# A change to a kernel

A Trainium2 kernel in raw Bass. Each change is traced through the code before it is run; then its result is given, and at the end why.

## The inputs

From the reference program:

~~~python
kernel_name = 'mk_perceiver_d1_seqx_r4_82c844'
~~~

The reference program's inputs, by name, type and shape:

~~~text
x: float32 [1, 256, 512]
ctx_2048: float32 [1, 4096, 512]
L0_xattn_Wq: float32 [512, 512]
L0_xattn_bq: float32 [512]
L0_xattn_Wkv: float32 [512, 1024]
L0_xattn_bkv: float32 [1024]
L0_xattn_Wp: float32 [512, 512]
L0_xattn_bp: float32 [512]
L0_attn_W_D_Q: float32 [512, 384]
L0_attn_W_U_Q: float32 [384, 2048]
L0_attn_W_Q_R: float32 [384, 1024]
L0_attn_W_D_KV: float32 [512, 128]
L0_attn_W_U_K: float32 [128, 2048]
L0_attn_W_K_R: float32 [512, 1024]
L0_attn_W_U_V: float32 [128, 2048]
L0_attn_W_O: float32 [2048, 512]
L0_ffn_w_gate: float32 [2048, 512]
L0_ffn_w_up: float32 [2048, 512]
L0_ffn_w_down: float32 [512, 2048]
~~~

## The kernel

This version passes the check below. Parts that the changes do not touch are left out, as marked.

~~~python
from contextlib import ExitStack
import math
import numpy as np
import concourse.bass as bass
from concourse import mybir
F32 = mybir.dt.float32
BF16 = mybir.dt.bfloat16
I32 = mybir.dt.int32
ALU = mybir.AluOpType
ACT = mybir.ActivationFunctionType
AX = mybir.AxisListType.X
P = 128
D = 512
N = 256
QT = N // P
M = 4096
KC = D // P
H, HD = 16, 32
G = 4
HG = H // G
# ... lines 21 to 26 left out
MAGIC = 12582912.0
EPS = 1e-5
LN255 = math.log(255.0)
BY_DVE = (0,)
NH, DH, DR = 16, 128, 64
DCQ, DCV = 384, 128
QC = DCQ // P
I = 2048
IB = I // P
def build(nc, x, ctxT, wkv, bkvT, wq, bq, wp, bp, wdq, wuq, wqr, wdkv, wuk, wkr, wuv, wo,
          wg, wu, wd, ident, identb, rotate, cosT, sinT, had, out):
    with ExitStack() as es:
        sk_dram = nc.dram_tensor("key_scales", [G, P, P], F32).ap()
# ... lines 40 to 42 left out
        def at(off, shape, dt=F32):
            n = int(np.prod(shape)) * (2 if dt == BF16 else 4)
            ap = arena[:, off // 4:(off + n) // 4]
            if dt != F32:
                ap = ap.bitcast(dt)
            if len(shape) == 2:
                ap = ap.rearrange("p (a b) -> p a b", a=shape[0])
            elif len(shape) == 3:
                ap = ap.rearrange("p (a b c) -> p a b c", a=shape[0], b=shape[1])
            return ap
# ... lines 53 to 57 left out
        o_ctx = place(4 * KC * M)
        o_v32 = place(4 * M)
        o_skb = place(3 * 4 * M // 2)
        o_sc = place(2 * 4 * M)
        o_p = place(2 * M)
# ... lines 63 to 117 left out
        ps = es.enter_context(nc.psum_tensor("ps", [P, 8, 512], F32))
        def sem(name):
            return es.enter_context(nc.semaphore(name))
        ld_ctx = [sem(f"ld_ctx{j}") for j in range(STEPS)]
        ld_wkv = [sem("ld_wk"), sem("ld_wv")]
        ld_x, ld_wq, ld_const, ld_bq = sem("ld_x"), sem("ld_wq"), sem("ld_const"), sem("ld_bq")
        ld_skb = [sem(f"ld_skb{b}") for b in range(3)]
        st_sk = sem("st_sk")
        chain = sem("dve_chain")
        achain = sem("act_chain")
        s_std, s_xn, s_xnT, s_xnTe, s_q, s_qb, s_qT, s_qTe = (sem(n) for n in (
            "std_done", "xn_done", "xnT_psum", "xnT_sbuf", "q_psum", "qb_done", "qT_psum", "qT_sbuf"))
        s_var = sem("var_done")
        kmax, kscale, kinvs = sem("k_max"), sem("k_scale"), sem("k_inverse")
        kproj, kevac, kx, kxu, kbr, kbt, kbe = (sem(n) for n in (
            "k_projected", "k_evacuated", "k_turned", "k_scaled", "k_rounded", "k_back", "k_stored"))
        vscale, vunit, kunit = sem("v_scales"), sem("v_units"), sem("k_units")
        vproj, vevac, vabs, vint, vtr, vst = (sem(n) for n in (
            "v_projected", "v_evacuated", "v_absmax", "v_rounded", "v_turned", "v_stored"))
        skt, sktE = sem("sk_turned"), sem("sk_evacuated")
        scs, scu, mf, eb, ex, pr = (sem(n) for n in (
            "scores_psum", "scores_scaled", "max_done", "exp_bias", "exp_done", "p_rounded"))
        rt, ri = sem("sum_done"), sem("sum_inverse")
        tp, tdve, tact, pv, pvu = (sem(n) for n in (
            "p_turned", "pT_by_dve", "pT_by_act", "pv_psum", "pv_used"))
        off = o_ctx
        mla = {}
        for name, shape in (("dq", [KC, DCQ]), ("dkv", [KC, DCV]), ("kr", [KC, NH * DR]), ("qr", [QC, NH * DR]),
                            ("uk", [NH * DH]), ("uq", [QC, NH * DH]), ("uv", [NH * DH])):
            mla[name] = at(off, shape)
            off += 4 * int(np.prod(shape))
        assert off <= o_skb
# ... lines 150 to 157 stand in the diff
        oTx = at(o_skb + 14336, [G, N])
        xn2 = at(o_skb + 18432, [QT, D])
        xnT2 = at(o_skb + 22528, [KC, N])
        qccT = at(o_skb + 26624, [4, N])
        cos_sb = at(o_skb + 30720, [N])
        sin_sb = at(o_skb + 31744, [N])
        wo_sb = at(o_skb, [NH, D])
        tt = [at(o_skb, [QT, I]), at(o_skb + 16384, [QT, I])]
        rest = o_skb + 32768
        e2 = at(rest, [2, QT, N])
        pT2 = at(rest + 4096, [2, QT, N])
        rtmp = at(rest + 8192, [2, N])
        rot_sb = at(rest + 10240, [P])
        ones = at(rest + 10752, [P])
# ... lines 172 to 182 stand in the diff
        qrT = at(o_p + 49152, [NH // 2, N])
        krT = at(o_p + 57344, [NH // 2, N])
        assert o_p + 65536 <= o_oall
# ... lines 186 to 194 stand in the diff
        wsum = small([12])
        wmean = small([3])
        winv = small([3])
# ... lines 198 to 206 stand in the diff
            "scores2", "bias2", "exp2", "p2_scaled", "p2_turned", "p2_stored", "av2", "av2_stored", "wo2_done"))
# ... lines 208 to 217 stand in the diff
        def jobs():
            x_of = lambda k: xnT2[:, k, :]
            q_of = lambda k: qccT[:, k, :]
            c_of = lambda k: qccT[:, QC, :]
            col = lambda name: (lambda k, m: mla[name][:, k, m * P:(m + 1) * P])
            out = [(qccT[:, 0:2, :], [(lambda k, m=m: mla["dq"][:, k, m * P:(m + 1) * P], x_of, KC) for m in (0, 1)]),
                   (qccT[:, 2:4, :], [(lambda k: mla["dq"][:, k, 2 * P:3 * P], x_of, KC),
                                      (lambda k: mla["dkv"][:, k, :], x_of, KC)])]
            out += pairs(krT, col("kr"), x_of, KC, NH // 2)
            out += pairs(qrT, col("qr"), q_of, QC, NH // 2)
            out += pairs(kbT, lambda k, m: mla["uk"][:, m * P:(m + 1) * P], c_of, 1, NH)
            out += pairs(qbT, col("uq"), q_of, QC, NH)
# ... lines 230 to 235 left out
        JOBS = jobs()
        NJ = len(JOBS)
        KR0, QR0, UK0, UQ0, V0 = 2, 6, 10, 18, 26
        NROPE = NH // 2
        need_w = {0: ["dq"], 1: ["dkv"], KR0: ["kr"], QR0: ["qr"], UK0: ["uk"], UQ0: ["uq"], V0: ["uv"]}
# ... lines 241 to 246 left out
        def skb_half(h, half):
            return 2 * h + half
        @block.sync
        def _(sp):
            sp.dma_start(x_sb, x.rearrange("(t p) d -> p t d", p=P)).then_inc(ld_x, 16)
            sp.dma_start(id32[:, :], ident).then_inc(ld_const, 16)
            sp.dma_start(idb[:, :], identb).then_inc(ld_const, 16)
            sp.dma_start(bkv_sb[:, :], bkvT).then_inc(ld_const, 16)
            sp.dma_start(bq_sb, bq.partition_broadcast(P)).then_inc(ld_bq, 16)
            sp.dma_start(wkv_sb[:, 0], wkv[:, 0, 0]).then_inc(ld_wkv[0], 16)
            for j in range(STEPS):
                if j == 1:
                    sp.dma_start(wq_sb, wq).then_inc(ld_wq, 16)
                sp.dma_start(ctx_sb[:, :, j * TOK:(j + 1) * TOK],
                             ctxT.rearrange("(k p) t -> p k t", p=P)[:, :, j * TOK:(j + 1) * TOK]
                             ).then_inc(ld_ctx[j], 16)
            sp.dma_start(wkv_sb[:, 1], wkv[:, 0, 1]).then_inc(ld_wkv[1], 16)
            for g in range(G):
                if g + 1 < G:
                    sp.wait_ge(kproj, STEPS * (g + 1))
                    sp.dma_start(wkv_sb[:, 0], wkv[:, g + 1, 0]).then_inc(ld_wkv[0], 16)
                sp.wait_ge(sktE, g + 1)
                sp.dma_start(sk_dram[g], skT[:, :]).then_inc(st_sk, 16)
                sp.wait_ge(st_sk, 16 * (g + 1))
                for hh in range(HG):
                    for half in range(2):
                        n = skb_half(HG * g + hh, half)
                        if n >= 3:
                            h3, f3 = (n - 3) // 2, (n - 3) % 2
                            sp.wait_ge(scu, NCH * (2 * h3 + 1) + 2 * f3 + 2)
                        src = sk_dram[g].rearrange("(h t) p -> h (t p)", h=HG)[
                            hh:hh + 1, half * (M // 2):(half + 1) * (M // 2)]
                        sp.dma_start(skb[:, n % 3], src.partition_broadcast(P)).then_inc(ld_skb[n % 3], 16)
                    if hh == 0 and g + 1 < G:
                        sp.wait_ge(vproj, STEPS * (g + 1))
                        sp.dma_start(wkv_sb[:, 1], wkv[:, g + 1, 1]).then_inc(ld_wkv[1], 16)
            sp.wait_ge(vproj, STEPS * G)
# ... lines 284 to 296 stand in the diff
            sp.wait_ge(st_out, 16 * QT)
        def proj_bank(n):
            return 4 if n < 2 * STEPS and n % 2 else 7
        def turn_bank(n):
            return 3 if n < STEPS and n % 2 else 5
# ... lines 302 to 304 left out
        def _(pe):
# ... lines 306 to 310 left out
            def turn_latents():
                for t in range(QT):
                    pe.wait_ge(s_xn, t + 1)
                    for k in range(KC):
                        last = pe.transpose(ps[:, t, k * P:(k + 1) * P], xn[:, t, k * P:(k + 1) * P], id32[:, :])
                    last.then_inc(s_xnT, 1)
            def project_queries():
                pe.wait_ge(ld_wq, 16)
                pe.wait_ge(s_xnTe, QT)
                for t in range(QT):
                    for k in range(KC):
                        last = pe.matmul(ps[:, t, :], xnT[:, k, t * P:(t + 1) * P], wq_sb[:, k, :],
                                         start=(k == 0), stop=(k == KC - 1))
# ... lines 324 to 486 left out
                                     start=(g == 0), stop=(g == G - 1))
                last.then_inc(oxp, 1)
            for t in range(QT):
                pe.wait_ge(s_xn, QT + t + 1)
                for k in range(KC):
# ... lines 492 to 519 stand in the diff
                if h >= 2:
                    pe.wait_ge(ex2, h - 1)
                a = DR * (h % 2)
                for t in range(QT):
                    o = ps[:, h % 2, t * N:(t + 1) * N]
                    q = slice(t * P, (t + 1) * P)
                    pe.matmul(o, qbT[:, h, q], kbT[:, h, :], start=True, stop=False)
                    last = pe.matmul(o, qrT[a:a + DR, h // 2, q], krT[a:a + DR, h // 2, :], start=False, stop=True)
                last.then_inc(sc2, 1)
            def turn2(h):
# ... lines 530 to 532 left out
                for kt in range(QT):
                    for t in range(QT):
                        last = pe.transpose(ps[:, 2 + h % 2, kt * N + t * P:kt * N + (t + 1) * P],
                                            e2[:, h % 2, t, kt * P:(kt + 1) * P], id32[:, :])
                last.then_inc(pt2, 1)
            def values2(h):
                pe.wait_ge(pe2, h + 1)
                if h >= 2:
                    pe.wait_ge(as2, h - 1)
# ... lines 542 to 560 stand in the diff
                if 0 <= i - 1 < NH:
                    turn2(i - 1)
                if 0 <= i - 2 < NH:
                    values2(i - 2)
                if 0 <= i - 3 < NH:
                    project2(i - 3)
            pe.wait_ge(ld_const, 64)
            for t in range(QT):
                pe.wait_ge(xis, t + 1)
                for k in range(KC):
# ... lines 571 to 585 stand in the diff
                pe.wait_ge(ue, n + 1)
                if n >= 2:
                    pe.wait_ge(ye, n - 1)
                for b in range(4):
                    last = pe.matmul(ps[:, 6 + n % 2, b * P:(b + 1) * P], uT[:, n % 2, b, :], had_sb,
                                     start=True, stop=True)
                last.then_inc(hp, 1)
            def down(t):
                pe.wait_ge(tie, 2 * t + 2)
                if t == 0:
                    pe.wait_ge(wdr, 4)
                for b in range(IB):
                    last = pe.matmul(ps[:, 2 + t, :], tiT[:, b, t * P:(t + 1) * P],
# ... lines 599 to 606 stand in the diff
                        last = pe.transpose(ps[:, half, :].bitcast(BF16)[:, b * P:(b + 1) * P],
# ... lines 608 to 614 stand in the diff
                    for b in range(4):
                        a = ((n % 4) * 4 + b) * P
                        last = pe.transpose(ps[:, 4 + n % 2, b * P:(b + 1) * P], tt[0][:, t, a:a + P], id32[:, :])
                    last.then_inc(ut, 1)
# ... lines 619 to 629 stand in the diff
        @block.vector
        def _(dve):
            linked = [0]
            def link(ins):
                linked[0] += 1
                ins.then_inc(chain, 1)
                dve.wait_ge(chain, linked[0])
            def round_to(dst, src, mark):
                dve.tensor_scalar(dst, src, MAGIC, -MAGIC, ALU.add, ALU.add).then_inc(mark, 1)
            def layernorm(src, dst, n):
                for t in range(QT):
                    link(dve.bn_stats(stats[:, t, :], src[:, t, :]))
                    link(dve.bn_aggr(mv[:, t, :], stats[:, t, :]))
                dve.tensor_scalar(rstd[:, :], mv[:, :, 1], EPS, None, ALU.add).then_inc(s_var, 1)
                dve.wait_ge(s_std, n + 1)
                link(dve.reciprocal(rstd[:, :], rstd[:, :]))
                for t in range(QT):
                    dve.tensor_scalar(dst[:, t, :], src[:, t, :], mv[:, t, 0:1], rstd[:, t:t + 1],
                                      ALU.subtract, ALU.mult).then_inc(s_xn, 1)
            def round_queries():
                dve.wait_ge(ld_bq, 16)
                for t in range(QT):
                    hs = slice(t * H, (t + 1) * H)
                    dve.wait_ge(s_q, t + 1)
                    link(dve.tensor_tensor(q32[:, t, :], ps[:, t, :], bq_sb, ALU.add))
                    link(dve.tensor_scalar(q32[:, t, :], q32[:, t, :], HD ** -0.5, None, ALU.mult))
                    heads = q32[:, t, :].rearrange("p (h d) -> p h d", h=H)
                    link(dve.tensor_reduce(qmax[:, hs], heads, AX, ALU.max, apply_absolute_value=True))
                    link(dve.tensor_scalar(sq[:, hs], qmax[:, hs], 1.0 / 127.0, 1e-8, ALU.mult, ALU.max))
                    link(dve.reciprocal(qinv[:, hs], sq[:, hs]))
                    link(dve.tensor_scalar(nsq[:, hs], sq[:, hs], -1.0, None, ALU.mult))
                    link(dve.tensor_tensor(heads, heads, qinv[:, hs].unsqueeze(2).broadcast_to([P, H, HD]),
                                           ALU.mult))
# ... lines 663 to 667 left out
            def key_max(g, j):
# ... lines 669 to 674 left out
                dve.tensor_reduce(scale_place(j), turned_keys(n), AX, ALU.max,
                                  apply_absolute_value=True).then_inc(kmax, 1)
# ... lines 677 to 682 left out
            def key_inverse(g, j):
# ... lines 684 to 686 left out
                dve.reciprocal(kinv[:, :].rearrange("p (t h) -> p t h", t=4), scale_place(j)).then_inc(kinvs, 1)
            def key_units(g, j):
# ... lines 689 to 692 left out
                dve.tensor_tensor(k32[:, n % 2, :].rearrange("p (a d) -> p a d", d=HD), turned_keys(n),
                                  kinv[:, :].unsqueeze(2).broadcast_to([P, H, HD]), ALU.mult).then_inc(kxu, 1)
            def max_values(g, j):
# ... lines 696 to 698 left out
                link(dve.tensor_reduce(vmax[:, j:j + 1], v32[:, j * TOK:(j + 1) * TOK], AX, ALU.max,
                                       apply_absolute_value=True))
                if j == STEPS - 1:
                    link(dve.tensor_reduce(sv[:, g:g + 1], vmax[:, :], AX, ALU.max))
                    link(dve.tensor_scalar(sv[:, g:g + 1], sv[:, g:g + 1], 1.0 / 127.0, 1e-8, ALU.mult, ALU.max))
                    dve.reciprocal(vinv[:, g:g + 1], sv[:, g:g + 1]).then_inc(vscale, 1)
            def scale_scores(u, c):
                h, n = u // QT, u * NCH + c
                half = skb_half(h, c // 2)
                dve.wait_ge(ld_skb[half % 3], 16 * (half // 3 + 1))
# ... lines 709 to 719 left out
            def score_max(u):
                dve.wait_ge(scu, (u + 1) * NCH)
                dve.tensor_reduce(mfin[:, u % 2:u % 2 + 1], smax[:, u % 2, :], AX, ALU.max).then_inc(mf, 1)
            def exp_bias(u):
# ... lines 724 to 727 left out
                dve.tensor_scalar(ebias[:, u % 2:u % 2 + 1], mfin[:, u % 2:u % 2 + 1], nsq[:, i:i + 1], LN255,
                                  ALU.mult, ALU.add).then_inc(eb, 1)
            def exp_sum(u):
                dve.tensor_tensor(rtot[:, u:u + 1], rsum[:, u, 0:1], rsum[:, u, 1:2], ALU.add).then_inc(rt, 1)
            def out_scale(u):
                dve.wait_ge(rt, u + 1)
                dve.reciprocal(rinv[:, u:u + 1], rtot[:, u:u + 1]).then_inc(ri, 1)
# ... lines 735 to 746 left out
            def store_out(u):
# ... lines 748 to 750 left out
                dve.tensor_scalar(o_all[:, t, h * HD:(h + 1) * HD], ps[:, 6, 0:HD], rinv[:, u:u + 1], None,
                                  ALU.mult).then_inc(pvu, 1)
# ... lines 753 to 795 left out
            for g in range(G):
                dve.tensor_scalar(wp_sb[:, g, :], wp_sb[:, g, :], sv[:, g:g + 1], None, ALU.mult).then_inc(wpp, 1)
            for t in range(QT):
                link(dve.tensor_tensor(xr[:, t, :], xr[:, t, :], bp_sb, ALU.add))
            for t in range(QT):
# ... lines 801 to 840 stand in the diff
            for i in range(NH + 3):
                if i < NH:
                    dve.wait_ge(sc2, i + 1)
                    if i >= 2:
                        dve.wait_ge(ex2, i - 1)
                    link(dve.tensor_reduce(nmax2[:, i % 2, :], ps[:, i % 2, :].rearrange("p (t k) -> p t k", t=QT),
                                           AX, ALU.max))
                    dve.tensor_scalar(nmax2[:, i % 2, :], nmax2[:, i % 2, :], -DH ** -0.5, None,
                                      ALU.mult).then_inc(nb2, 1)
                h = i - 1
                if 0 <= h < NH:
                    dve.wait_ge(ex2, h + 1)
                    link(dve.reciprocal(sum2[:, h % 2, :], sum2[:, h % 2, :]))
                    for t in range(QT):
                        ins = dve.tensor_scalar(e2[:, h % 2, t, :], e2[:, h % 2, t, :], sum2[:, h % 2, t:t + 1],
                                                None, ALU.mult)
                    ins.then_inc(pn2, 1)
# ... lines 858 to 917 stand in the diff
                                         ALU.mult, ALU.add).then_inc(fin, 1)
        @block.gpsimd
        def _(pool):
            def round_keys(g, j):
# ... lines 922 to 926 left out
                pool.tensor_scalar(k, k, 1.0, MAGIC, ALU.mult, ALU.add).then_inc(kunit, 1)
# ... lines 928 to 930 left out
                pool.tensor_scalar(kb[:, n % 2, :], k, 1.0, -MAGIC, ALU.mult, ALU.add).then_inc(kbr, 1)
            def round_values(g, c):
# ... lines 933 to 935 left out
                pool.tensor_scalar(v, v, vinv[:, g:g + 1], MAGIC, ALU.mult, ALU.add).then_inc(vunit, 1)
# ... lines 937 to 939 left out
                pool.tensor_scalar(vb[:, c % 2, :], v, 1.0, -MAGIC, ALU.mult, ALU.add).then_inc(vint, 1)
# ... lines 941 to 946 left out
                    round_keys(todo[0][0], todo[0][1] - 1)
                    round_keys(todo[0][0], todo[0][1])
                if 0 <= s < UNITS and s % SLOTS == 0:
                    round_values(s // SLOTS, 3)
# ... lines 951 to 957 stand in the diff
                pool.wait_ge(wdch, n + 2)
# ... lines 959 to 965 stand in the diff
                act.wait_ge(s_var, n + 1)
                act.activation(rstd[:, :], rstd[:, :], ACT.Sqrt).then_inc(s_std, 1)
            def store_latents():
                for t in range(QT):
                    act.wait_ge(s_xnT, t + 1)
                    act.activation(xnT[:, :, t * P:(t + 1) * P], ps[:, t, :].rearrange("p (k a) -> p k a", k=KC),
                                   ACT.Copy).then_inc(s_xnTe, 1)
            def store_queries():
                act.wait_ge(s_qT, 1)
                act.activation(qT.rearrange("p g (t a) -> p g t a", t=QT),
                               ps[:, 2, :].bitcast(BF16).rearrange("p (t g a) -> p g t a", t=QT, g=G),
                               ACT.Copy).then_inc(s_qTe, 1)
            def store_projection(g, t):
# ... lines 979 to 981 left out
                if t < STEPS:
# ... lines 983 to 985 left out
                    act.activation(k32[:, n % 2, :], ps[:, bank, :], ACT.Identity,
                                   bias=bkv_sb[:, g:g + 1]).then_inc(kevac, 1)
                else:
# ... lines 989 to 991 left out
                    act.activation(v32[:, j * TOK:(j + 1) * TOK], ps[:, bank, :], ACT.Identity,
                                   bias=bkv_sb[:, G + g:G + g + 1]).then_inc(vevac, 1)
            def store_keys(g, t):
                if 2 <= t <= STEPS + 1:
# ... lines 996 to 998 left out
                    act.activation(kT[:, g % 2, (t - 2) * TOK:(t - 1) * TOK],
                                   ps[:, 6, :].bitcast(BF16)[:, 0:TOK], ACT.Copy).then_inc(kbe, 1)
                if t == STEPS + 3:
# ... lines 1002 to 1004 left out
                    act.activation(skT[:, :], ps[:, 6, 0:P], ACT.Copy).then_inc(sktE, 1)
            def exponentials(u, half):
                i = (u % QT) * H + u // QT
                act.wait_ge(eb, u + 1)
                part = sc[:, u % 2, half * (M // 2):(half + 1) * (M // 2)]
                act.activation(part, part, ACT.Exp, bias=ebias[:, u % 2:u % 2 + 1],
                               scale=sq[:, i:i + 1], accum_out=rsum[:, u, half:half + 1]).then_inc(ex, 1)
            def store_pT(u, q):
# ... lines 1013 to 1015 left out
                act.activation(pT[:, 8 * q:8 * q + 8, :].rearrange("p a b -> p (a b)"),
                               ps[:, p_bank(u, q), :].bitcast(BF16), ACT.Copy).then_inc(tact, 1)
            def store_values(g, c):
# ... lines 1019 to 1021 left out
                act.activation(vI[:, g % 2, 8 * c:8 * c + 8, :].rearrange("p a b -> p (a b)"),
                               ps[:, 6, :].bitcast(BF16), ACT.Copy).then_inc(vst, 1)
# ... lines 1024 to 1058 left out
            act.dma_start(cos_sb, cosT).then_inc(ld_rope, 16)
            act.dma_start(sin_sb, sinT).then_inc(ld_rope, 16)
            act.wait_ge(pr, UNITS)
            act.dma_start(rot_sb, rotate).then_inc(ld_rope, 16)
            act.dma_start(had_sb, had).then_inc(ld_const, 16)
            for t in range(QT):
                act.wait_ge(oxt, t + 1)
                act.activation(oTx[:, :, t * P:(t + 1) * P], ps[:, t, :].rearrange("p (k a) -> p k a", k=G),
                               ACT.Copy).then_inc(oxe, 1)
            std(1)
            for t in range(QT):
# ... lines 1070 to 1082 stand in the diff
                    if i >= 2:
                        act.wait_ge(pt2, i - 1)
                    for t in range(QT):
                        ins = act.activation(e2[:, i % 2, t, :], ps[:, i % 2, t * N:(t + 1) * N], ACT.Exp,
                                             bias=nmax2[:, i % 2, t:t + 1], scale=DH ** -0.5,
                                             accum_out=sum2[:, i % 2, t:t + 1])
                    ins.then_inc(ex2, 1)
                h = i - 1
                if h >= 0:
                    act.wait_ge(pt2, h + 1)
                    if h >= 2:
# ... lines 1094 to 1099 stand in the diff
                act.activation(xiT[:, :, t * P:(t + 1) * P],
                               ps[:, 4 + t, :].bitcast(BF16)[:, 0:D].rearrange("p (k a) -> p k a", k=KC),
                               ACT.Copy).then_inc(xie, 1)
# ... lines 1103 to 1120 stand in the diff
                               scale=I ** -0.5).then_inc(ye, 1)
            for n in range(8):
                act.wait_ge(ut, n + 1)
                if n >= 2:
                    act.wait_ge(hp, n - 1)
                act.activation(uT[:, n % 2, :, :], ps[:, 4 + n % 2, :].rearrange("p (a b) -> p a b", a=4),
                               ACT.Copy).then_inc(ue, 1)
# ... lines 1128 to 1130 left out
            for t in range(QT):
                for half in range(2):
                    act.wait_ge(tit, 2 * t + half + 1)
                    act.activation(tiT[:, 8 * half:8 * half + 8, t * P:(t + 1) * P],
                                   ps[:, half, :].bitcast(BF16).rearrange("p (a b) -> p a b", a=8),
                                   ACT.Copy).then_inc(tie, 1)
def constants():
    f = np.float32
    inv = (1.0 / f(10000.0) ** (np.arange(0, DR, 2, dtype=f) / f(DR))).astype(f)
    ang = np.arange(N, dtype=f)[:, None] * inv[None, :]
# ... lines 1141 to 1148 left out
    had = np.ones((1, 1), f)
# ... lines 1150 to 1153 left out
def kernel(x, ctx_2048, L0_xattn_Wq, L0_xattn_bq, L0_xattn_Wkv, L0_xattn_bkv, L0_xattn_Wp, L0_xattn_bp,
# ... lines 1155 to 1164 left out
    arrays = dict(
# ... lines 1166 to 1171 left out
        wd=rows(np.asarray(L0_ffn_w_down).T).reshape(P, 4, 2048), ident=c["ident"],
# ... lines 1173 to 1175 left out
    ins, fed = {}, {}
    for name, a in arrays.items():
        a = np.ascontiguousarray(a)
        fed["in_" + name] = a
        ins[name] = nc.dram_tensor("in_" + name, a.shape, mybir.dt.from_np(a.dtype), kind="ExternalInput").ap()
# ... lines 1181 to 1184 left out
~~~

## The check

Each version is built for the chip and then run in the instruction-level simulator with its race detector on. The run must end, and the outputs must be finite and agree with the reference within bounds. A version can fail by a data race, a semaphore race, a deadlock, NaN or inf, wrong values, a read of memory that it has not written, or a refusal by the build. The simulator fills memory that was never written with NaN and refuses most reads of bytes that still belong to an earlier tile. The race detector takes semaphore waits and drains, with what follows from them, as order. Queue order serves between TensorE's matmuls and transposes, except in the row-tile case below; on another engine it does not order a compute instruction's write after an earlier compute instruction's read, whatever the distance. It also counts as data races, when nothing orders them, two engines on one PSUM bank and 32-partition quadrant, reads included; two matmuls from different row tiles of one tiling mode into one bank and quadrant; and two Pool instructions in which different Q7 cores both read or both write the same 16 partitions, the cores being counted from each operand's start partition. A wait on an engine's compute instruction covers its earlier compute instructions. Most reads of SBUF or PSUM bytes last written under another tensor's name are refused, padding included.

## Change 1, to the kernel above

~~~diff
--- before.py
+++ after.py
@@ -150,8 +150,10 @@
         WCH = 2048
         wg32 = at(o_ctx + 8192, [KC, I])
         wu32 = at(o_ctx + 8192 + 32768, [KC, I])
-        wgb = [at(o_ctx + 8192 * k, [I], BF16) for k in range(KC)]
-        wub = [at(o_ctx + 32768 + 8192 * k, [I], BF16) for k in range(KC)]
+        wgb = [at(o_ctx + o, [I], BF16) for o in (0, 4096, 8192, 12288)]
+        wub = [at(o_ctx + o, [I], BF16) for o in (73728, 77824, 40960, 45056)]
+        wdb = [at(o_ctx + 57344 + 4096 * k, [WCH], BF16) for k in range(4)]
+        wd32 = [at(o_ctx + o, [WCH]) for o in (16384, 24576, 32768, 49152)]
         wp_sb = at(o_skb, [G, D])
         bp_sb = at(o_skb + 8192, [D])
         xr = at(o_skb + 10240, [QT, D])
@@ -172,11 +174,12 @@
         had_sb = at(rest + 11264, [P])
         xi = at(rest + 11776, [QT, D], BF16)
         xiT = at(rest + 13824, [KC, N], BF16)
-        sil = at(rest + 15872, [2, D])
+        sil = at(rest + 15872, [4, D])
+        junk = at(rest + 15872, [WCH])
         uT = at(rest + 19968, [2, 4, P])
         tiT = at(rest, [IB, N], BF16)
         xn3 = pT2.rearrange("p a b c -> p (a b c)").rearrange("p (a b) -> p a b", a=QT)
-        assert rest + 24064 <= o_p
+        assert rest + 24064 <= o_p and o_ctx + 73728 + 8192 <= o_skb
         qbT = at(o_p, [NH, N])
         v2 = at(o_p + 16384, [QT, NH * DH])
         kbT = at(o_p + 32768, [NH, N])
@@ -186,9 +189,6 @@
         oT2 = qbT
         y_sb = at(o_p, [QT, I])
         ti = at(o_p + 16384, [QT, I], BF16)
-        wd32 = at(o_p + 32768, [4, WCH])
-        wdb = [at(o_p + 24576 + 8192 * k, [WCH], BF16) for k in range(4)]
-        ti_f32 = at(o_p + 16384, [2 * WCH])
         x1 = o_all
         nmax2 = small([2, QT])
         sum2 = small([2, QT])
@@ -198,9 +198,12 @@
         amax = small([QT])
         ascale = small([QT])
         deq = small([3, QT])
+        MEAN_AT = (0, 6, 12)
+        BF = 84
         ld_a = {n: sem("ld_w_" + n) for n in mla}
         ld_xr, ld_wp, ld_rope = sem("ld_xr"), sem("ld_wp"), sem("ld_rope")
-        ld_wo, ld_g, ld_u, ld_d = sem("ld_wo"), sem("ld_gate"), sem("ld_up"), sem("ld_down")
+        ld_wo, ld_g, ld_u = sem("ld_wo"), sem("ld_gate"), sem("ld_up")
+        ld_d = [sem(f"ld_down{k}") for k in range(4)]
         oxt, oxe, wpp, oxp, x1s = (sem(n) for n in ("ox_turned", "ox_stored", "wp_scaled", "ox_projected", "x1_done"))
         pj, pja, pjd, rp, rpu = (sem(n) for n in ("job_done", "job_by_act", "job_by_dve", "rotated", "rope_done"))
         sc2, nb2, ex2, pn2, pt2, pe2, av2, as2, wo2 = (sem(n) for n in (
@@ -208,10 +211,27 @@
         ones_s, wgs, wum, gq = sem("ones_set"), sem("w_summed"), sem("w_mean"), sem("gate_up_rounded")
         xis, xit, xie, gp, ga, gd = (sem(n) for n in (
             "xi_done", "xi_turned", "xi_stored", "gate_up_psum", "silu_done", "gated"))
-        wda, wdm, wdsc, wdr, wdch = sem("down_abs"), sem("down_mean_psum"), sem("down_scale"), sem("down_rounded"), sem("pool_chain")
+        wdsc, wdr, wdch, tern = sem("down_scale"), sem("down_rounded"), sem("pool_chain"), sem("ternary_steps")
+        fwp, bfd, bfp = sem("butterflies_by_pool"), sem("butterfly_steps"), sem("butterfly_steps_by_pool")
         fw, ut, ue, hp, ye, tis, tit, tie, dn, fin, st_out = (sem(n) for n in (
             "butterflies", "u_turned", "u_stored", "had_psum", "y_stored", "ti_done", "ti_turned", "ti_stored",
             "down_psum", "x3_done", "st_out"))
+        def rope_after(n):
+            r = n - (UQ0 - 1)
+            return r if 0 <= r < NROPE else None
+        def rope_raw(r):
+            return JOBS[KR0 + r][0]
+        def butterflies(eng, t, cols, mark, done):
+            for stage in range(4):
+                src, dst = tt[stage % 2], tt[(stage + 1) % 2]
+                a, b = (m[:, t, :].rearrange("p (n two m w) -> p n two m w", two=2, m=1 << stage, w=P)
+                        for m in (src, dst))
+                eng.tensor_tensor(b[:, :, 0, :, cols], a[:, :, 0, :, cols], a[:, :, 1, :, cols],
+                                  ALU.add).then_inc(mark, 1)
+                eng.tensor_tensor(b[:, :, 1, :, cols], a[:, :, 0, :, cols], a[:, :, 1, :, cols],
+                                  ALU.subtract).then_inc(mark, 1)
+                eng.wait_ge(mark, 8 * t + 2 * stage + 2)
+            eng.sem_inc(done, 1)
         def pairs(dst, w, src, kc, blocks):
             return [(dst[:, b:b + 2, :], [(lambda k, m=m: w(k, m), src, kc) for m in (b, b + 1)])
                     for b in range(0, blocks, 2)]
@@ -284,13 +304,15 @@
             sp.wait_ge(vint, NCH * G)
             for name, src in (("dq", wdq), ("dkv", wdkv), ("kr", wkr), ("qr", wqr), ("uk", wuk), ("uq", wuq), ("uv", wuv)):
                 sp.dma_start(mla[name], src).then_inc(ld_a[name], 16)
+            sp.wait_ge(pj, UQ0)
+            sp.dma_start(wg32, wg).then_inc(ld_g, 16)
             sp.wait_ge(pj, NJ)
-            sp.dma_start(wg32, wg).then_inc(ld_g, 16)
             sp.wait_ge(rpu, NROPE)
             sp.dma_start(wo_sb, wo).then_inc(ld_wo, 16)
             sp.dma_start(wu32, wu).then_inc(ld_u, 16)
-            sp.wait_ge(sc2, NH)
-            sp.dma_start(wd32, wd).then_inc(ld_d, 16)
+            for k in range(4):
+                sp.wait_ge(tern, 3 * (KC if k < 3 else KC + 2))
+                sp.dma_start(wd32[k], wd[:, k]).then_inc(ld_d[k], 16)
             for t in range(QT):
                 sp.wait_ge(fin, t + 1)
                 sp.dma_start(out.rearrange("(t p) d -> t p d", p=P)[t], x1[:, t, :]).then_inc(st_out, 16)
@@ -492,28 +514,32 @@
                     last = pe.transpose(ps[:, 4 + t, k * P:(k + 1) * P], xn2[:, t, k * P:(k + 1) * P], id32[:, :])
                 last.then_inc(s_xnT, 1)
             pe.wait_ge(s_xnTe, 2 * QT)
+            pe.wait_ge(ld_rope, 48)
             for n, (dst, products) in enumerate(JOBS):
                 for name in need_w.get(n, []):
                     pe.wait_ge(ld_a[name], 16)
                 if n == QR0:
                     pe.wait_ge(pja, 1)
                     pe.wait_ge(pjd, 1)
-                if n >= 8:
-                    pe.wait_ge(pjd if n % 2 else pja, (n - 8) // 2 + 1)
+                if n >= 6:
+                    pe.wait_ge(pjd if n % 2 else pja, (n - 6) // 2 + 1)
                 width = 512 // len(products)
                 for b, (lhs, rhs, kc) in enumerate(products):
                     for k in range(kc):
-                        last = pe.matmul(ps[:, n % 8, b * width:(b + 1) * width], lhs(k), rhs(k),
+                        last = pe.matmul(ps[:, n % 6, b * width:(b + 1) * width], lhs(k), rhs(k),
                                          start=(k == 0), stop=(k == kc - 1))
                 last.then_inc(pj, 1)
-            pe.wait_ge(ld_rope, 48)
+                r = rope_after(n)
+                if r is not None:
+                    pe.wait_ge(pjd if r % 2 else pja, (KR0 + r) // 2 + 1)
+                    if r >= 2:
+                        pe.wait_ge(rpu, r - 1)
+                    for b in range(2):
+                        last = pe.matmul(ps[:, 6 + r % 2, b * N:(b + 1) * N], rot_sb, rope_raw(r)[:, b, :],
+                                         start=True, stop=True)
+                    last.then_inc(rp, 1)
             pe.wait_ge(pja, NJ // 2)
             pe.wait_ge(pjd, NJ // 2)
-            for r in range(NROPE):
-                raw = (krT if r < NROPE // 2 else qrT)[:, 2 * (r % (NROPE // 2)):2 * (r % (NROPE // 2)) + 2, :]
-                for b in range(2):
-                    last = pe.matmul(ps[:, r, b * N:(b + 1) * N], rot_sb, raw[:, b, :], start=True, stop=True)
-                last.then_inc(rp, 1)
             def scores2(h):
                 if h == 0:
                     pe.wait_ge(rpu, NROPE)
@@ -542,19 +568,19 @@
                 for kt in range(QT):
                     last = pe.matmul(ps[:, 4 + h % 2, 0:N], v2[:, kt, h * DH:(h + 1) * DH], pT2[:, h % 2, kt, :],
                                      start=(kt == 0), stop=(kt == QT - 1))
-                if h == 8:
-                    pe.wait_ge(wgs, 8)
+                if h in MEAN_AT:
+                    a = MEAN_AT.index(h)
+                    pe.wait_ge(wgs, 4 * (a + 1))
                     pe.wait_ge(ones_s, 1)
-                    last = pe.matmul(ps[:, 4, N:N + 8], ones, wsum[:, 0:8], start=True, stop=True)
+                    last = pe.matmul(ps[:, 4, N:N + 4], ones, wsum[:, 4 * a:4 * a + 4], start=True, stop=True)
                 last.then_inc(av2, 1)
             def project2(h):
                 pe.wait_ge(as2, h + 1)
                 if h == 0:
                     pe.wait_ge(ld_wo, 16)
                 for t in range(QT):
-                    last = pe.matmul(ps[:, 6 + t, :], oT2[:, h, t * P:(t + 1) * P], wo_sb[:, h, :],
-                                     start=(h == 0), stop=(h == NH - 1))
-                last.then_inc(wo2, 1)
+                    pe.matmul(ps[:, 6 + t, :], oT2[:, h, t * P:(t + 1) * P], wo_sb[:, h, :],
+                              start=(h == 0), stop=(h == NH - 1)).then_inc(wo2, 1)
             for i in range(NH + 3):
                 if i < NH:
                     scores2(i)
@@ -571,15 +597,15 @@
                     last = pe.transpose(ps[:, 4 + t, :].bitcast(BF16)[:, k * P:(k + 1) * P],
                                         xi[:, t, k * P:(k + 1) * P], idb[:, :])
                 last.then_inc(xit, 1)
-            pe.wait_ge(gq, 8)
+            pe.wait_ge(tern, 24)
             pe.wait_ge(xie, QT)
             for n in range(QT * 4):
                 t, c = n // 4, n % 4
-                if n >= 2:
-                    pe.wait_ge(gd, n - 1)
+                if n >= 4:
+                    pe.wait_ge(gd, n - 3)
                 for b, w in ((0, wgb), (1, wub)):
                     for k in range(KC):
-                        last = pe.matmul(ps[:, 2 * b + n % 2, :], xiT[:, k, t * P:(t + 1) * P],
+                        last = pe.matmul(ps[:, 4 * b + n % 4, :], xiT[:, k, t * P:(t + 1) * P],
                                          w[k][:, c * 512:(c + 1) * 512], start=(k == 0), stop=(k == KC - 1))
                 last.then_inc(gp, 1)
             def hadamard(n):
@@ -599,8 +625,8 @@
                                      wdb[b // 4][:, (b % 4) * D:(b % 4 + 1) * D], start=(b == 0), stop=(b == IB - 1))
                 last.then_inc(dn, 1)
             def turn_ti(t):
-                pe.wait_ge(tis, t + 1)
                 for half in range(2):
+                    pe.wait_ge(tis, 2 * t + half + 1)
                     if t:
                         pe.wait_ge(tie, half + 1)
                     for b in range(8):
@@ -608,7 +634,9 @@
                                             ti[:, t, (8 * half + b) * P:(8 * half + b + 1) * P], idb[:, :])
                     last.then_inc(tit, 1)
             for t in range(QT):
+                pe.wait_ge(gd, 8)
                 pe.wait_ge(fw, t + 1)
+                pe.wait_ge(fwp, t + 1)
                 for n in range(4 * t, 4 * t + 4):
                     if n >= 2:
                         pe.wait_ge(ue, n - 1)
@@ -619,11 +647,6 @@
                     if n > 4 * t:
                         hadamard(n - 1)
                 hadamard(4 * t + 3)
-                if t == 0:
-                    pe.wait_ge(wda, 1)
-                    pe.wait_ge(gd, 8)
-                    pe.matmul(ps[:, 0, 0:1], ones, wsum[:, 8:9], start=True, stop=True).then_inc(wdm, 1)
-            pe.wait_ge(wdsc, 1)
             for t in range(QT):
                 turn_ti(t)
                 down(t)
@@ -801,40 +824,41 @@
                 dve.wait_ge(oxp, t + 1)
                 link(dve.tensor_tensor(x1[:, t, :], ps[:, 2 + t, :], xr[:, t, :], ALU.add))
             layernorm(x1, xn2, 1)
-            for n in range(1, NJ, 2):
-                dst, products = JOBS[n]
-                dve.wait_ge(pj, n + 1)
-                if len(products) == 2:
-                    dve.tensor_copy(dst, ps[:, n % 8, :].rearrange("p (a b) -> p a b", a=2)).then_inc(pjd, 1)
-                else:
-                    dve.tensor_copy(dst, ps[:, n % 8, :]).then_inc(pjd, 1)
             dve.memset(ones, 1.0).then_inc(ones_s, 1)
-            dve.wait_ge(ld_rope, 48)
-            for r in range(NROPE):
-                raw = (krT if r < NROPE // 2 else qrT)[:, 2 * (r % (NROPE // 2)):2 * (r % (NROPE // 2)) + 2, :]
+            def rope(r):
+                raw = rope_raw(r)
                 dve.wait_ge(rp, r + 1)
-                link(dve.tensor_tensor(rtmp, ps[:, r, :].rearrange("p (a b) -> p a b", a=2),
+                link(dve.tensor_tensor(rtmp, ps[:, 6 + r % 2, :].rearrange("p (a b) -> p a b", a=2),
                                        sin_sb.unsqueeze(1).broadcast_to([P, 2, N]), ALU.mult))
                 link(dve.tensor_tensor(raw, raw, cos_sb.unsqueeze(1).broadcast_to([P, 2, N]), ALU.mult))
                 link(dve.tensor_tensor(raw, raw, rtmp, ALU.add))
                 dve.sem_inc(rpu, 1)
-            def weights_chunk(i):
-                k = i % KC
-                w = (wg32, wu32)[i % 8 // KC][:, k, :]
-                if i < 8:
-                    if k == 0:
-                        dve.wait_ge((ld_g, ld_u)[i // KC], 16)
-                    dve.tensor_reduce(wsum[:, i:i + 1], w, AX, ALU.add, apply_absolute_value=True).then_inc(wgs, 1)
+            for n in range(NJ):
+                dst, products = JOBS[n]
+                if n % 2:
+                    dve.wait_ge(pj, n + 1)
+                    if len(products) == 2:
+                        dve.tensor_copy(dst, ps[:, n % 6, :].rearrange("p (a b) -> p a b", a=2)).then_inc(pjd, 1)
+                    else:
+                        dve.tensor_copy(dst, ps[:, n % 6, :]).then_inc(pjd, 1)
+                if n == UQ0 - 1:
+                    dve.wait_ge(ld_rope, 48)
+                if rope_after(n) is not None:
+                    rope(rope_after(n))
+            def ternary(i):
+                c, step = i // 3, i % 3
+                a, k = c // KC, c % KC
+                w = (wg32, wu32)[a][:, k, :]
+                if i:
+                    dve.wait_ge(tern, i)
+                if i % 12 == 0:
+                    dve.wait_ge(wgs, 4 * (a + 1))
+                if step == 0:
+                    dve.tensor_scalar(w, w, winv[:, a:a + 1], MAGIC, ALU.mult, ALU.add).then_inc(tern, 1)
+                elif step == 1:
+                    dve.tensor_scalar(w, w, MAGIC + 1.0, MAGIC - 1.0, ALU.min, ALU.max).then_inc(tern, 1)
                 else:
-                    a = (i - 8) // KC
-                    ternary(w, (wgb, wub)[a][k], winv[:, a:a + 1], gq)
-            def ternary(w, dst, inv, mark):
-                link(dve.tensor_scalar(w, w, inv, MAGIC, ALU.mult, ALU.add))
-                link(dve.tensor_scalar(w, w, MAGIC + 1.0, MAGIC - 1.0, ALU.min, ALU.max))
-                dve.tensor_scalar(dst, w, -MAGIC, None, ALU.add).then_inc(mark, 1)
-                dve.wait_ge(mark, mark_count[0] + 1)
-                mark_count[0] += 1
-            mark_count = [0]
+                    dve.tensor_scalar((wgb, wub)[a][k], w, -MAGIC, None, ALU.add).then_inc(tern, 1)
             def mean_of(a, total):
                 link(dve.tensor_scalar(wmean[:, a:a + 1], total, 1.0 / (I * D), EPS, ALU.mult, ALU.max))
                 link(dve.reciprocal(winv[:, a:a + 1], wmean[:, a:a + 1]))
@@ -858,60 +882,61 @@
                 h = i - 2
                 if 0 <= h < NH:
                     dve.wait_ge(av2, h + 1)
-                    if h == 8:
-                        for a in range(2):
-                            link(dve.tensor_reduce(wmean[:, a:a + 1], ps[:, 4, N + 4 * a:N + 4 * a + 4], AX, ALU.add))
-                            mean_of(a, wmean[:, a:a + 1])
+                    if h in MEAN_AT:
+                        a = MEAN_AT.index(h)
+                        link(dve.tensor_reduce(wmean[:, a:a + 1], ps[:, 4, N:N + 4], AX, ALU.add))
+                        mean_of(a, wmean[:, a:a + 1])
+                        if a == 2:
+                            dve.sem_inc(wdsc, 1)
                     dve.tensor_copy(oT2[:, h, :], ps[:, 4 + h % 2, 0:N]).then_inc(as2, 1)
-                if i < 8 or i >= 11:
-                    weights_chunk(i if i < 8 else i - 3)
-            def quantise(src, dst, mark, t, clip_tmp):
-                link(dve.tensor_reduce(amax[:, t:t + 1], src, AX, ALU.max, apply_absolute_value=True))
-                link(dve.tensor_scalar(amax[:, t:t + 1], amax[:, t:t + 1], EPS, None, ALU.max))
-                link(dve.reciprocal(ascale[:, t:t + 1], amax[:, t:t + 1]))
-                link(dve.tensor_scalar(ascale[:, t:t + 1], ascale[:, t:t + 1], 128.0, None, ALU.mult))
-                link(dve.tensor_scalar(src, src, ascale[:, t:t + 1], MAGIC, ALU.mult, ALU.add))
-                link(dve.tensor_scalar(src, src, MAGIC + 127.0, MAGIC - 128.0, ALU.min, ALU.max))
-                dve.tensor_scalar(dst, src, -MAGIC, None, ALU.add).then_inc(mark, 1)
-            for t in range(QT):
-                dve.wait_ge(wo2, NH)
-                link(dve.tensor_tensor(x1[:, t, :], x1[:, t, :], ps[:, 6 + t, :], ALU.add))
+                if 3 <= i < 15:
+                    ternary(2 * (i - 3))
+                    ternary(2 * (i - 3) + 1)
+            def scales_of(c):
+                link(dve.tensor_scalar(amax[:, c], amax[:, c], EPS, 1.0 / 128.0, ALU.max, ALU.mult))
+                link(dve.reciprocal(ascale[:, c], amax[:, c]))
+            def to_units(src, t):
+                return dve.tensor_scalar(src, src, ascale[:, t:t + 1], MAGIC, ALU.mult, ALU.add)
+            def clip(dst, src):
+                return dve.tensor_scalar(dst, src, MAGIC + 127.0, -MAGIC, ALU.min, ALU.add)
+            dve.wait_ge(wo2, QT * NH)
+            for t in range(QT):
+                ins = dve.tensor_tensor(x1[:, t, :], x1[:, t, :], ps[:, 6 + t, :], ALU.add)
+            link(ins)
             layernorm(x1, xn3, 2)
             dve.wait_ge(s_xn, 3 * QT)
             for t in range(QT):
-                quantise(xn3[:, t, :], xi[:, t, :], xis, t, None)
+                ins = dve.tensor_reduce(amax[:, t:t + 1], xn3[:, t, :], AX, ALU.max, apply_absolute_value=True)
+            link(ins)
+            scales_of(slice(0, QT))
+            for t in range(QT):
+                ins = to_units(xn3[:, t, :], t)
+            link(ins)
+            for t in range(QT):
+                clip(xi[:, t, :], xn3[:, t, :]).then_inc(xis, 1)
             for a in range(2):
-                link(dve.tensor_scalar(deq[:, a, :], amax[:, :], wmean[:, a:a + 1], 1.0 / 128.0, ALU.mult, ALU.mult))
+                ins = dve.tensor_scalar(deq[:, a, :], amax[:, :], wmean[:, a:a + 1], None, ALU.mult)
+            link(ins)
             dve.sem_inc(wum, 1)
-            def butterflies(t):
-                for stage in range(4):
-                    src, dst = tt[stage % 2], tt[(stage + 1) % 2]
-                    w = P << stage
-                    a = src[:, t, :].rearrange("p (n two w) -> p n two w", two=2, w=w)
-                    b = dst[:, t, :].rearrange("p (n two w) -> p n two w", two=2, w=w)
-                    dve.tensor_tensor(b[:, :, 0, :], a[:, :, 0, :], a[:, :, 1, :], ALU.add)
-                    ins = dve.tensor_tensor(b[:, :, 1, :], a[:, :, 0, :], a[:, :, 1, :], ALU.subtract)
-                    if stage < 3:
-                        link(ins)
-                ins.then_inc(fw, 1)
-            for t in range(QT):
-                for n in range(4 * t, 4 * t + 4):
-                    c = n % 4
-                    dve.wait_ge(ga, n + 1)
-                    ins = dve.scalar_tensor_tensor(tt[0][:, t, c * 512:(c + 1) * 512], ps[:, 2 + n % 2, :],
-                                                   deq[:, 1, t:t + 1], sil[:, n % 2, :], ALU.mult, ALU.mult)
-                    ins.then_inc(gd, 1)
+            def gated(n):
+                t, c = n // 4, n % 4
+                dve.wait_ge(ga, n + 1)
+                dve.scalar_tensor_tensor(tt[0][:, t, c * 512:(c + 1) * 512], ps[:, 4 + n % 4, :],
+                                         deq[:, 1, t:t + 1], sil[:, n % 4, :], ALU.mult, ALU.mult).then_inc(gd, 1)
+            for t in range(QT):
+                for c in range(4):
+                    gated(4 * t + c)
                 dve.wait_ge(gd, 4 * t + 4)
-                butterflies(t)
-            dve.wait_ge(wdm, 1)
-            link(dve.tensor_copy(wmean[:, 2:3], ps[:, 0, 0:1]))
-            mean_of(2, wmean[:, 2:3])
-            dve.sem_inc(wdsc, 1)
+                butterflies(dve, t, slice(0, BF), bfd, fw)
             for t in range(QT):
                 dve.wait_ge(ye, 4 * t + 4)
-                quantise(y_sb[:, t, :], ti[:, t, :], tis, t, None)
-                link(dve.tensor_scalar(deq[:, 2, t:t + 1], amax[:, t:t + 1], wmean[:, 2:3], 1.0 / 128.0,
-                                       ALU.mult, ALU.mult))
+                link(dve.tensor_reduce(amax[:, t:t + 1], y_sb[:, t, :], AX, ALU.max, apply_absolute_value=True))
+                scales_of(slice(t, t + 1))
+                link(to_units(y_sb[:, t, :], t))
+                for half in range(2):
+                    part = slice(half * I // 2, (half + 1) * I // 2)
+                    clip(ti[:, t, part], y_sb[:, t, part]).then_inc(tis, 1)
+                link(dve.tensor_scalar(deq[:, 2, t:t + 1], amax[:, t:t + 1], wmean[:, 2:3], None, ALU.mult))
             for t in range(QT):
                 dve.wait_ge(dn, t + 1)
                 dve.scalar_tensor_tensor(x1[:, t, :], ps[:, 2 + t, :], deq[:, 2, t:t + 1], x1[:, t, :],
@@ -951,7 +976,7 @@
             n = 0
             pool.wait_ge(wdsc, 1)
             for k in range(4):
-                w = wd32[:, k, :]
+                w = wd32[k]
                 pool.tensor_scalar(w, w, winv[:, 2:3], MAGIC, ALU.mult, ALU.add).then_inc(wdch, 1)
                 pool.wait_ge(wdch, n + 1)
                 pool.tensor_scalar(w, w, MAGIC + 1.0, MAGIC - 1.0, ALU.min, ALU.max).then_inc(wdch, 1)
@@ -959,7 +984,11 @@
                 n += 2
                 if k:
                     pool.wait_ge(wdr, k)
+                pool.wait_ge(tern, 3 * (KC + (3 if k < 2 else 4)))
                 pool.tensor_scalar(wdb[k], w, 1.0, -MAGIC, ALU.mult, ALU.add).then_inc(wdr, 1)
+            for t in range(QT):
+                pool.wait_ge(gd, 4 * t + 4)
+                butterflies(pool, t, slice(BF, P), bfp, fwp)
         @block.scalar
         def _(act):
             def std(n):
@@ -1070,13 +1099,20 @@
                 act.wait_ge(s_xnT, QT + t + 1)
                 act.activation(xnT2[:, :, t * P:(t + 1) * P], ps[:, 4 + t, :].rearrange("p (k a) -> p k a", k=KC),
                                ACT.Copy).then_inc(s_xnTe, 1)
+            def abs_sum(w, column):
+                if column:
+                    act.wait_ge(wgs, column)
+                act.activation(junk, w, ACT.Abs, accum_out=wsum[:, column:column + 1]).then_inc(wgs, 1)
             for n in range(0, NJ, 2):
                 dst, products = JOBS[n]
                 act.wait_ge(pj, n + 1)
                 if len(products) == 2:
-                    act.activation(dst, ps[:, n % 8, :].rearrange("p (a b) -> p a b", a=2), ACT.Copy).then_inc(pja, 1)
+                    act.activation(dst, ps[:, n % 6, :].rearrange("p (a b) -> p a b", a=2), ACT.Copy).then_inc(pja, 1)
                 else:
-                    act.activation(dst, ps[:, n % 8, :], ACT.Copy).then_inc(pja, 1)
+                    act.activation(dst, ps[:, n % 6, :], ACT.Copy).then_inc(pja, 1)
+                if n in (V0 - 2, V0):
+                    act.wait_ge(ld_g, 16)
+                    abs_sum(wg32[:, (n - V0 + 2) // 2, :], (n - V0 + 2) // 2)
             for i in range(NH + 1):
                 if i < NH:
                     act.wait_ge(nb2, i + 1)
@@ -1094,6 +1130,14 @@
                         act.wait_ge(av2, h - 1)
                     act.activation(pT2[:, h % 2, :, :], ps[:, 2 + h % 2, :].rearrange("p (a b) -> p a b", a=QT),
                                    ACT.Copy).then_inc(pe2, 1)
+                if i < 2:
+                    abs_sum(wg32[:, 2 + i, :], 2 + i)
+                elif 3 <= i < 7:
+                    act.wait_ge(ld_u, 16)
+                    abs_sum(wu32[:, i - 3, :], KC + i - 3)
+                elif 10 <= i < 14:
+                    act.wait_ge(ld_d[i - 10], 16)
+                    abs_sum(wd32[i - 10], 2 * KC + i - 10)
             std(2)
             for t in range(QT):
                 act.wait_ge(xit, t + 1)
@@ -1103,18 +1147,10 @@
             act.wait_ge(wum, 1)
             for n in range(QT * 4):
                 act.wait_ge(gp, n + 1)
-                if n >= 2:
-                    act.wait_ge(gd, n - 1)
-                act.activation(sil[:, n % 2, :], ps[:, n % 2, :], ACT.Silu,
+                if n >= 4:
+                    act.wait_ge(gd, n - 3)
+                act.activation(sil[:, n % 4, :], ps[:, n % 4, :], ACT.Silu,
                                scale=deq[:, 0, n // 4:n // 4 + 1]).then_inc(ga, 1)
-            act.wait_ge(ld_d, 16)
-            act.wait_ge(gp, QT * 4)
-            act.activation(y_sb.rearrange("p a b -> p (a b)"), wd32[:, 0:2, :].rearrange("p a b -> p (a b)"), ACT.Abs,
-                           accum_out=wsum[:, 9:10]).then_inc(achain, 1)
-            act.activation(ti_f32, wd32[:, 2:4, :].rearrange("p a b -> p (a b)"), ACT.Abs,
-                           accum_out=wsum[:, 10:11]).then_inc(achain, 1)
-            act.wait_ge(achain, 2)
-            act.activation(wsum[:, 8:9], wsum[:, 9:10], ACT.Identity, bias=wsum[:, 10:11]).then_inc(wda, 1)
             def store_y(n):
                 act.wait_ge(hp, n + 1)
                 act.activation(y_sb[:, n // 4, (n % 4) * 512:(n % 4 + 1) * 512], ps[:, 6 + n % 2, :], ACT.Copy,
~~~

### Trace

1. Hunks, in order.
- Layout: new `wgb`, `wub`, `wdb`, `wd32` offsets in `o_ctx`; `sil` becomes 4 slots; `junk` added; `ti_f32` dropped.
- Names: `MEAN_AT`, `BF = 84`, `ld_d` as four semaphores, `tern`, `fwp`, `bfd`, `bfp`, and a shared `butterflies`.
- SP: `wg32` loads after `pj` 18; `wd32[k]` loads after `tern` 12 or 18.
- PE: jobs on banks n%6, ropes on banks 6/7 among the jobs, three mean matmuls, `wo2` per t, gate/up on all eight banks, `tis` per half.
- DVE: ropes among the jobs, `ternary` steps, batched quantise, butterflies on columns 0:84.
- Pool: `tern` waits, butterflies on columns 84:128.
- ACT: `abs_sum` into `junk`; `sil` n%4.

2. Layout in bytes from `o_ctx`. `mla`: dq 0–6144, dkv –8192, kr –24576, qr –36864, uk –45056, uq –69632, uv –77824. `wg32` is 8192–40960 and `wu32` is 40960–73728. Does the early `wg32` load hit live weights? It covers kr, qr and part of uk, whose last job is 17; `sp.wait_ge(pj, UQ0)` is 18, and matmuls complete in order. `wu32` waits for `pj` NJ.

3. `wgb` at 0 and 4096 lies over dq/dkv, whose jobs are done. `wgb[2]`, `wgb[3]` lie in `wg32[0]`, consumed by chunk 0. `wub[0]` lies over uv, and DVE has waited `pj` 34 through job 33. `wub[1]` at 77824–81920 is the old v32 tail. Could Pool still read it? SP waits `vint, NCH * G` before the `ld_a` loads, PE waits those, and DVE waits `pj`: ordered. The end, 81920, is what the assert compares with `o_skb`, which follows 65536 + 16384 bytes.

4. `wd32[0..2]` are exactly `wg32[1..3]`; `tern` 12 ends chunks 0–3. `wd32[3]` at 49152 is `wu32[1]`, chunk 5, ended at `tern` 18. `wdb[0]`, `wdb[1]` at 57344–65536 are `wu32[2]`, chunk 6, and Pool waits 21. `wdb[2]`, `wdb[3]` are `wu32[3]`, and Pool waits 24. ACT's reads of the same chunks precede through `wgs` 4 and 8 at ternary steps 0 and 12.

5. Job banks. Job 6 reuses bank 0 and waits `pja` (0)//2+1 = 1. Job 23 reuses bank 5 and waits `pjd` 9, which DVE gives with job 17, before rope 0. Job 33 waits `pjd` 14, given by job 27. First writes to banks 4/5 follow `s_xnTe` 4; banks 2/3 follow `s_xn`, which DVE gives after reading `oxp` results.

6. Ropes. r = n−17 for n 17..24, raw = `JOBS[2 + r][0]`, krT for r 0..3 and qrT for 4..7. Rope 0 waits `pja` 2, job 2; rope 7 waits `pjd` 5, job 9. Bank 6+r%2 is reused after `rpu` r−1, so rope 2 needs `rpu` 1, and DVE finished rope 0 after job 17. Can this lock? Rope 0 on DVE needs `rp` 1, and PE needs nothing later from DVE for it. `scores2(0)` keeps `rpu` 8, which also frees banks 6/7 for `project2`.

7. `ones` memset now precedes the job copies. It lies in the old score buffer at rest+10752. DVE has passed `s_std` 2, and ACT ran `std(1)` after `act.wait_ge(pr, UNITS)`, so old readers are finished. `junk`, written later by ACT, has the same wait in front.

8. `abs_sum` columns: 0 and 1 at n = 24, 26; 2 and 3 at i = 0, 1; 4–7 at i = 3–6; 8–11 at i = 10–13. Each nonzero column waits `wgs` column, ordering the overwrite of `junk`. `values2(0)` runs at PE i=2 and waits 4, reached after ACT i=1, which needs only `pt2` 1 and `nb2` 2. `values2(6)` at PE i=8 waits 8 from ACT i=6.

9. Does `values2(12)` at PE i=14 form a cycle? It waits `wgs` 12 from ACT i=13, which waits `ld_d[3]`, hence `tern` 18, which DVE reaches at i=11 (steps 16, 17). ACT i=10 waits `ld_d[0]`, hence `tern` 12, which DVE reaches at i=8. Neither DVE point needs the later ACT work. No cycle.

10. Means. All of `MEAN_AT` are even, so bank 4 is right. The ones matmul follows the finished values group, so clearing bits harms nothing. DVE reduces N:N+4 before the `as2` copy, and PE reuses bank 4 only after that `as2`. `winv[0]` is ready at i=2 against ternary at 3; `winv[1]` at 8 against step 12 at i=9.

11. Pool reads `wd32[k]` without a wait on `ld_d`. `wdsc` follows `av2` 13, which follows `wgs` 12, which follows ACT's four `ld_d` waits. Data and ACT reads are both covered.

12. Quantise. `amax` becomes max(amax, EPS)/128 and `ascale` its reciprocal; the factor is a power of two, and `deq` drops its 1/128 to match. The lower clip is gone: |x|·`ascale` can exceed 128 only by rounding, and adding `MAGIC` returns −128. The upper `MAGIC + 127` remains. Each batch is closed by `link(ins)` on its last instruction, which covers earlier ones. `wo2` reaches 32 = `QT * NH`.

13. Gate/up. Banks n%4 and 4+n%4; n=4 waits `gd` 1 on PE and ACT. Banks 4/5 held the xi turns, covered by `xie`; banks 6/7 held the projection, read by DVE before `xis`. The weights are covered by `tern` 24.

14. `sil` is 8192 bytes at rest+15872, ending 24064, while `uT` starts at 19968. So slots 2 and 3 share bytes with `uT`. ACT writes `uT` only after `ut`, and PE's `ut` follows `pe.wait_ge(gd, 8)`: all `sil` reads are finished. ACT's earlier `junk` writes precede `sil` through PE's `wgs` 12 and then `gp`.

15. Butterflies. The view n, two, m, w with m = 1<<stage, w = 128 splits each block by column; pairs stay at equal columns, so DVE 0:84 and Pool 84:128 are disjoint and need nothing from each other. Waits run 2, 4, 6, 8 and then 10..16, matching eight increments per t. Operands have three free dims, which the three-dimensional tensor_tensor pattern holds with the partition apart, as the Trainium skill's SBUF page describes partitions carried separately. All are SBUF, legal for Pool. Pool starts from `gd` 4t+4, and DVE's gated(4..7) writes `tt[0][:, 1]`, not t=0. `tt` over `wo_sb` follows `wo2` 32.

16. Tail. PE waits `fw`, `fwp` and `gd` 8 before banks 4–7; this also covers banks 0–3 for `turn_ti` and `down`, since `gated` follows `ga`. `tis` 2t+half+1 matches halves of 1024 columns. The removed ACT abs block wrote scratch only; `y_sb` now follows `hp`, which PE issues long after its `oT2` reads. `down` waits `wdr` 4.

17. Names and counts. The old local `butterflies` is removed, so the shared one is called. Eight semaphores replace three.

18. Weighing: no fault is found. The riskiest new access is `uT` written over `sil` slots 2 and 3, closed by `pe.wait_ge(gd, 8)` before `ut`; next are `wdb` over `wu32`, closed by Pool's `tern` wait. The forecast is that the version passes.

Verdict before the run: it passes the check (chance of passing: 88 in 100).

### Result

The version passed the check.

## Why change 1 passed

A near version failed with a semaphore race:

~~~text
SemaphoreRace: Activation (I-7647) waits for semaphore $176 ld_down >= 16, which can be met by SP (I-169) (incremented it to 16) and also by SP (I-173) (incremented it to 48): on hardware the wait may pass after either.
~~~

From that version to this one:

~~~diff
--- before.py
+++ after.py
@@ -203,5 +203,6 @@
         ld_a = {n: sem("ld_w_" + n) for n in mla}
         ld_xr, ld_wp, ld_rope = sem("ld_xr"), sem("ld_wp"), sem("ld_rope")
-        ld_wo, ld_g, ld_u, ld_d = sem("ld_wo"), sem("ld_gate"), sem("ld_up"), sem("ld_down")
+        ld_wo, ld_g, ld_u = sem("ld_wo"), sem("ld_gate"), sem("ld_up")
+        ld_d = [sem(f"ld_down{k}") for k in range(4)]
         oxt, oxe, wpp, oxp, x1s = (sem(n) for n in ("ox_turned", "ox_stored", "wp_scaled", "ox_projected", "x1_done"))
         pj, pja, pjd, rp, rpu = (sem(n) for n in ("job_done", "job_by_act", "job_by_dve", "rotated", "rope_done"))
@@ -312,5 +313,5 @@
             for k in range(4):
                 sp.wait_ge(tern, 3 * (KC if k < 3 else KC + 2))
-                sp.dma_start(wd32[k], wd[:, k]).then_inc(ld_d, 16)
+                sp.dma_start(wd32[k], wd[:, k]).then_inc(ld_d[k], 16)
             for t in range(QT):
                 sp.wait_ge(fin, t + 1)
@@ -1136,5 +1137,5 @@
                     abs_sum(wu32[:, i - 3, :], KC + i - 3)
                 elif 10 <= i < 14:
-                    act.wait_ge(ld_d, 16 * (i - 9))
+                    act.wait_ge(ld_d[i - 10], 16)
                     abs_sum(wd32[i - 10], 2 * KC + i - 10)
             std(2)
~~~

The easiest place to break was the load of the four `wd32` parts. SP passes `tern` 12 once and then issues three loads back to back, because `3 * (KC if k < 3 else KC + 2)` gives 12, 12, 12, 18. All three can be in flight together.

The near version counted them on one `ld_d` and had ACT wait `16 * (i - 9)`. Its message says that the wait for 16 can be met by SP (I-169), at 16, and also by SP (I-173), at 48. I-173 is likely the third load. The rule comes from the message and from the Trainium skill's DMA page: up to 16 engines finish independently, so increments of a later transfer can fill the count of an earlier one.

In this version `.then_inc(ld_d[k], 16)` with `act.wait_ge(ld_d[i - 10], 16)` gives each semaphore one transfer, so 16 can only mean that part k has landed. Pool has no `ld_d` wait of its own. It is covered through `wdsc`, which follows `av2` 13, `wgs` 12 and ACT's four waits. On a chip the shared count could let ACT sum stale bytes (not run).

The trace in hindsight. The forecast was right. Steps 9 and 11 carry the load path: no cycle through `tern`, and Pool covered by ACT's four waits. No step says why `ld_d` had to be split; step 17 only counts it, so the main risk was passed without being named.

Step 8, "needs only `pt2` 1 and `nb2` 2": `abs_sum` for column 3 at i = 1 also waits `wgs` 3; no cycle results.

Step 16, "wrote scratch only": the removed block also wrote `wsum` columns 9 and 10 and their sum in column 8, the input of the old mean matmul. Columns 8 to 11 and the matmul at h = 12 replace them.

Step 3 rests partly on left-out accesses to the old `v32`. The pass settles that, and the dropped lower clip in step 12, for the simulator.

To carry over. When one load is split into several that are issued without waiting for each other or for the waits on the earlier parts, check that every partial wait has a semaphore that only its own transfer increments.
